# A change to a kernel

A Trainium2 kernel in raw Bass. Each change is traced through the code before it is run; then its result is given, and at the end why.

## The inputs

The reference program's inputs, by name, type and shape:

~~~text
x: float32 [64, 256, 256]
ctx_768: float32 [64, 120, 192]
L0_xattn_Wq: float32 [256, 256]
L0_xattn_Wk: float32 [192, 256]
L0_xattn_Wv: float32 [192, 256]
L0_xattn_Wo: float32 [256, 256]
L0_xattn_bo: float32 [256]
L0_ffn_ln1_g: float32 [256]
L0_ffn_ln1_b: float32 [256]
L0_ffn_w1: float32 [1024, 256]
L0_ffn_b1: float32 [1024]
L0_ffn_ln2_g: float32 [1024]
L0_ffn_ln2_b: float32 [1024]
L0_ffn_w2: float32 [256, 1024]
L0_ffn_b2: float32 [256]
~~~

## The kernel

This version passes the check below. Parts that the changes do not touch are left out, as marked.

~~~python
from contextlib import ExitStack
import numpy as np
import concourse.bass as bass
from concourse import mybir
P = 128
ALU = mybir.AluOpType
ACT = mybir.ActivationFunctionType
AX = mybir.AxisListType
F32 = mybir.dt.float32
F16 = mybir.dt.float16
BF16 = mybir.dt.bfloat16
HEADS = 8
LN_EPS = 1e-5
QMAX = 127.0
CLIP = 1e-5
MAGIC = 12582912.0
HALF_ONE = 1536.0
MAGIC_H = MAGIC + float(0x6600)
def live(b, n):
    return not isinstance(b, int) or 0 <= b < n
def after(eng, sem, count):
    if not (isinstance(count, int) and count <= 0):
        eng.wait_ge(sem, count)
def steps(eng, first, last, skew_first, skew_last, body, unroll=2, aside={}):
    skew_last -= (skew_last - skew_first) % unroll
    for i in range(first, skew_first):
# ... lines 27 to 36 left out
def xattn_ffn(nc, KV, x, x_t, ctx_t_in, wq, wk, wv, wo, bo, ln1_g, ln1_b, w1, b1, ln2_g, ln2_b, w2, b2, out):
    NB, ROWS, D = x.shape
    KP = ctx_t_in.shape[3]
    F = w1.shape[2]
    T = ROWS // P
    C = D // P
    FC = F // P
    HD = D // HEADS
    HC = HEADS // C
    HALF = P // 2
    RB = ROWS // 32
    SCALE = float(HD) ** -0.5
    NBIAS = 6
    b1_rows = nc.dram_tensor("b1_rows", [NBIAS, F], BF16, kind="Internal").ap()
    r_rows = nc.dram_tensor("r_rows", [NB, ROWS], F32, kind="Internal").ap()
    with ExitStack() as ctx:
        def sb(name, shape, dt=F32, scope=ctx):
            return scope.enter_context(nc.sbuf_tensor(name, shape, dt))
        def sem(name):
            return ctx.enter_context(nc.semaphore(name))
        banks = ctx.enter_context(nc.psum_tensor("banks", [P, 8, 512], F32))
        bank = [banks[:, n, :] for n in range(4)]
# ... lines 59 to 62 left out
        ones = sb("ones", [P, P])
        head_map = sb("head_map", [P, C, HC, RB])
        head_row = sb("head_row", [P, C])
        block_row = sb("block_row", [P, RB])
        block_sel = sb("block_sel", [P, RB], F16)
        head_sel = sb("head_sel", [P, C, KP], F16)
        wq_c = sb("wq_c", [P, C, D])
# ... lines 70 to 89 left out
        kv_load = sem("kv_load")
        s_sel = sem("s_sel")
        w_load = sem("w_load")
        b1_load = sem("b1_load")
        rows_load = sem("rows_load")
        bias_stored = sem("bias_stored")
        bias_load = sem("bias_load")
        b2_done = sem("b2_done")
        s_const = sem("s_const")
        bias_clear = sem("bias_clear")
        r_spread = sem("r_spread")
        r_spread_ps = sem("r_spread_ps")
        r_first = sem("r_first")
        s_id = sem("s_id")
        s_map = sem("s_map")
        s_head = sem("s_head")
        wq_sum = sem("wq_sum")
        wq_centred = sem("wq_centred")
        mag_done = sem("mag_done")
# ... lines 109 to 116 left out
        xt_loaded = [sem(f"xt_loaded{p}") for p in range(2)]
# ... lines 118 to 120 left out
        r_stored = [sem(f"r_stored{p}") for p in range(2)]
        r_loaded = [sem(f"r_loaded{p}") for p in range(2)]
# ... lines 123 to 126 left out
        kvq_ps = sem("kvq_ps")
        q_done = sem("q_done")
# ... lines 129 to 171 left out
        q_p = proj[:, :, 512 - ROWS:512]
# ... lines 173 to 252 left out
        xt = sb("xt", [P, 2, C, ROWS], scope=early_mem)
        x_sq = sb("x_sq", [P, 2, T, D], BF16, scope=early_mem)
        x1_sq = sb("x1_sq", [P, 2, T, D], BF16, scope=early_mem)
        r_bc = sb("r_bc", [P, 2, ROWS], scope=early_mem)
# ... lines 257 to 290 left out
        y2_last = [bank[3][:, 0:D], pair_a[:, 0, 0:D]]
        g_t_last_words = g_t_last[:, :, :, :].rearrange("p t f n -> p t (f n)").bitcast(F32)
        g_t_words = g_t[:, :, :, :].rearrange("p t f n -> p t (f n)").bitcast(F32)
        y2_p = bank[2].rearrange("p (t n) -> p t n", t=T)
        y2_tiles = [y2_p[:, t, :] for t in range(T)]
        biast_p = bank[3][:, 512 - P:512]
        u_p = [pair_a.rearrange("p a n -> p (a n)"), pair_b.rearrange("p a n -> p (a n)")]
        A0, L0, L1 = -5, 28, NB - 5
        FFN_L0, FFN_L1, FFN_END = 8, NB - 3, NB + 3
        N_CONST = 7
        SPLIT = (0, (NB - 12) // 2, NB - 12, NB)
        W_STEP = 4
        def left(b):
            return min(b, NB) if isinstance(b, int) else b
        with nc.Block() as block:
            @block.sync
            def _(sp):
                def load_rows():
                    for dst, src in ((g1_bc, ln1_g), (b1n_bc, ln1_b), (b2_bc, b2)):
                        sp.dma_start(dst[:, :], src.rearrange("(a n) -> a n", a=1).to_broadcast([P, D])).then_inc(rows_load, 16)
                def load_bias():
                    sp.dma_start(b1_cols[:, :], b1.rearrange("(p n) -> p n", p=P)).then_inc(b1_load, 16)
                def load_weight(n):
                    part = slice(n % 4 * F * C // 4, (n % 4 + 1) * F * C // 4)
                    raw, src = ((w1_raw, w1), (w2_raw, w2))[n // 4]
                    sp.dma_start(raw[:, :, :].rearrange("p a n -> p (a n)")[:, part],
                                 src.rearrange("p a n -> p (a n)")[:, part]).then_inc(w_load, 16)
                def store_bias():
                    sp.wait_ge(s_b1, 4)
                    for row, parts in ((0, 3), (3, 2), (5, 1)):
                        sp.dma_start(b1_rows[row:row + parts].rearrange("r (p n) -> p r n", p=P),
                                     b1_part[:, 0:parts, :]).then_inc(bias_stored, 16)
                def place_bias():
                    sp.wait_ge(bias_stored, 16 * 3)
                    for k in range(HC):
                        sp.dma_start(bias_mov[32 * k:32 * k + NBIAS, :], b1_rows[:, :]).then_inc(bias_load, 16)
                def load_last():
                    sp.dma_start(wo_sb[:, :, :], wo.rearrange("(c p) n -> p c n", p=P)).then_inc(s_load, 16)
                    sp.dma_start(bo_bc[:, :], bo.rearrange("(a n) -> a n", a=1).to_broadcast([P, D])).then_inc(s_load, 16)
                def load_gains():
                    sp.wait_ge(x_ssq, NB * T)
                    for dst, src in ((g2_bc, ln2_g), (b2n_bc, ln2_b)):
                        sp.wait_ge(kvq_ps, NB)
                        sp.dma_start(dst[:, :], src.rearrange("(a n) -> a n", a=1).to_broadcast([P, F])).then_inc(gains_loaded, 16)
                aside = {-3: load_last, 0: load_rows, W_STEP - 1: load_bias, W_STEP + 9: store_bias, W_STEP + 13: place_bias, NB - 1: load_gains}
                aside.update({W_STEP + n: (lambda n=n: load_weight(n)) for n in range(8)})
                def store_r(b, q):
                    sp.wait_ge(r_done, b + 1)
                    sp.dma_start(r_rows[b].rearrange("(p t) -> p t", t=T), x_r[:, q, :]).then_inc(r_stored[q], 16)
                def turn_rows(b, r):
                    sp.wait_ge(hq_cast, b + 1)
                    sp.dma_start(h_t[:, b, :, :], hq[:, r, :, :].rearrange("p t n -> p (t n)"), transpose=True).then_inc(turned[r], 16)
                def load_turned(b, q):
                    after(sp, q_done, b - 1)
                    sp.dma_start(ctx_t[:, q, :, :], ctx_t_in[b]).then_inc(ctx_loaded[q], 16)
                    after(sp, h_centred, b - 6)
                    sp.dma_start(xt[:, q, :, :], x_t[b]).then_inc(xt_loaded[q], 16)
                def attn(i, n):
                    p, q = n % 2, 1 - n % 2
                    b = i - 5
                    if live(b, NB):
                        turn_rows(b, (n + 3) % 4)
                    b = i + 5
                    if isinstance(i, int) and i == -3:
                        load_turned(0, 0)
                        load_turned(1, 1)
                    if live(b, NB):
                        after(sp, x_ssq, (b - 1) * T)
                        sp.dma_start(x_in[:, q, :, :], x[b].rearrange("(t p) n -> p t n", p=P)).then_inc(x_loaded[q], 16)
                    b = i + 3
                    if live(b, NB) and not (isinstance(i, int) and i <= -2):
                        load_turned(b, q)
                    b = i + 2
                    if live(b, NB) and not (isinstance(b, int) and b == 0):
                        after(sp, q_done, b - 1)
                        sp.wait_ge(r_stored[p], i * 8 + 16 + 8 * p)
                        sp.dma_start(r_bc[:, p, :], r_rows[b].rearrange("(a n) -> a n", a=1).to_broadcast([P, ROWS])).then_inc(r_loaded[p], 16)
                    b, r = i - 1, (n + 3) % 4
                    if live(b, NB):
                        after(sp, x1_stored[r], (b - r) * 4)
                        sp.dma_start(xr[:, r, :, :], x[b].rearrange("(t p) n -> p t n", p=P)).then_inc(xr_loaded[r], 16)
                    b, r = i - 4, n
                    if live(b, NB):
                        sp.wait_ge(b2_done, b + 1)
                        sp.dma_start(out[b].rearrange("(t p) n -> p t n", p=P), xr[:, r, :, :]).then_inc(x1_stored[r], 16)
                    b = i + 3
                    if isinstance(i, int) and i == -3:
                        store_r(1, 1)
                    elif live(b, NB) and not (isinstance(i, int) and i == -2):
                        store_r(b, q)
                steps(sp, A0, NB + 5, L0, L1, attn, 4, aside)
                for r in range(4):
                    sp.wait_ge(x1_stored[r], NB * 4)
                sp.wait_ge(bias_load, 16 * HC)
                def store_last(b, t, count):
                    sp.wait_ge(last_out, count)
                    sp.dma_start(out[b].rearrange("(t p) n -> p t n", p=P)[:, t, :], res[:, b % 4, t, :]).then_inc(last_stored, 16)
# ... lines 388 to 392 left out
            def _(pool):
                for n, m in enumerate((ident_h, ident_b)):
                    pool.memset(m[:, :], 0.0).then_inc(s_id, 1)
                    pool.wait_ge(s_id, 2 * n + 1)
                    pool.affine_select(out=m[:, :], in_=m[:, :], compare_op=ALU.not_equal, fill=1.0,
                                       base=0, pattern=[[-1, P]], channel_multiplier=1).then_inc(s_id, 1)
                for m, value in ((neg_half, -0.5), (eps_t, LN_EPS), (inv_d3, 1.0 / D ** 3),
                                 (var_mul, (1.0 + LN_EPS) / D), (var_add, LN_EPS * LN_EPS)):
                    pool.memset(m[:, :], value).then_inc(s_const, 1)
                pool.memset(head_map[:, :, :, :], 0.0).then_inc(s_map, 1)
                pool.wait_ge(s_map, 1)
                pool.affine_select(out=head_map[:, :, :, :], in_=head_map[:, :, :, :], compare_op=ALU.not_equal, fill=1.0,
                                   base=0, pattern=[[-RB, C], [-32, HC], [-1, RB]], channel_multiplier=1).then_inc(s_map, 1)
                pool.wait_ge(s_const, N_CONST)
                def bias_here():
                    pool.wait_ge(s_load, 16 * 2)
                def weight_part(n):
                    m, part = n // 2, n % 2
                    raw = (w1_raw, w2_raw)[m][:, :, :].rearrange("p a n -> p (a n)")[:, part * C * F // 2:(part + 1) * C * F // 2]
                    return m, raw
                def round_weight(n):
                    m, raw = weight_part(n)
                    pool.wait_ge(mean_done, 2)
                    pool.wait_ge(h_affine, W_STEP + 12 + 2 * n)
                    pool.tensor_scalar(raw, raw, w_inv[:, m:m + 1], MAGIC, ALU.mult, ALU.add).then_inc(w_rounded, 1)
                def clamp_weight(n):
                    m, raw = weight_part(n)
                    pool.wait_ge(w_rounded, n + 1)
                    pool.wait_ge(h_affine, W_STEP + 13 + 2 * n)
                    pool.tensor_scalar(raw, raw, MAGIC + 1.0, MAGIC - 1.0, ALU.min, ALU.max).then_inc(w_clamped, 1)
                weight_steps = {W_STEP + 14 + 2 * n: (lambda n=n: round_weight(n)) for n in range(4)}
                weight_steps.update({W_STEP + 15 + 2 * n: (lambda n=n: clamp_weight(n)) for n in range(4)})
                def split_scales(m):
# ... lines 426 to 430 left out
                    pool.wait_ge(bias_clear, 1)
                    pool.tensor_copy(bias_row[:, v, :, 0:3], h_inv[:, v, :].unsqueeze(3).to_broadcast([P, n, T, 3])).then_inc(split_chain, 1)
                    pool.wait_ge(split_chain, k + 1)
                    pool.tensor_tensor(h_res[:, v, :], h_inv[:, v, :], bias_row[:, v, :, 0], ALU.subtract).then_inc(split_chain, 1)
                    pool.wait_ge(split_chain, k + 2)
                    pool.tensor_copy(bias_row[:, v, :, 3:5], h_res[:, v, :].unsqueeze(3).to_broadcast([P, n, T, 2])).then_inc(split_chain, 1)
                def split_rest(m):
                    v = slice(SPLIT[m], SPLIT[m + 1])
# ... lines 439 to 445 left out
                def clear_bias():
                    pool.memset(bias_row[:, :, :, :], 0.0).then_inc(bias_clear, 1)
                split_steps = {NB - 6: lambda: split_scales(0), NB - 5: lambda: split_rest(0),
                               NB - 4: lambda: split_scales(1), NB - 3: lambda: split_rest(1)}
                aside = {-2: clear_bias, -1: bias_here, 1: lambda: pool.wait_ge(rows_load, 16 * 3)}
                def add_bo(b, r):
                    pool.wait_ge(xr_loaded[r], (b - r) * 4 + 16)
                    pool.tensor_tensor(xr[:, r, :, :], xr[:, r, :, :], bo_bc[:, :].unsqueeze(1).to_broadcast([P, T, D]),
                                       ALU.add).then_inc(xr_done, 1)
                def add_b2(b, r):
                    pool.wait_ge(h_centred, b + 1)
                    pool.tensor_tensor(xr[:, r, :, :], xr[:, r, :, :], b2_bc[:, :].unsqueeze(1).to_broadcast([P, T, D]),
                                       ALU.add).then_inc(b2_done, 1)
                def quantise(b, r):
                    q = r % 2
# ... lines 461 to 474 left out
                def attn(i, n):
                    p, q = n % 2, 1 - n % 2
                    b = i - 3
                    if live(b, NB):
                        scale_rows(b, q)
                    b = i + 3
                    if live(b, NB):
                        pool.wait_ge(x_ssq, b * T + T)
                        pool.tensor_tensor(x_var[:, q, :], x_dev[:, q, :], inv_d3[:, :], ALU.mult).then_inc(r_chain, 1)
                        pool.wait_ge(r_chain, b * 2 + 1)
                        pool.tensor_tensor(x_ve[:, q, :], x_var[:, q, :], eps_t[:, :], ALU.add).then_inc(r_chain, 1)
                        pool.wait_ge(r_chain, b * 2 + 2)
                        after(pool, r_stored[q], (b - q) * 8 - 16 * (1 - q))
                        if isinstance(b, int) and b == 2:
                            pool.wait_ge(r_spread, 1)
                        pool.tensor_tensor(x_r[:, q, :], x_ve[:, q, :], neg_half[:, 0:T], ALU.pow).then_inc(r_done, 1)
                    if isinstance(i, int) and i in weight_steps:
                        weight_steps[i]()
                    if isinstance(i, int) and i in split_steps:
                        split_steps[i]()
                    if isinstance(i, int) and i == NB - 1:
                        pool.wait_ge(h_affine, NB - 3)
                        add_bo(NB - 2, 2)
                    b = i - 3
                    if live(b, NB):
                        quantise(b, (n + 1) % 4)
                    if live(b, NB - 4):
                        add_b2(b, (n + 1) % 4)
                    b = i - 1
                    if live(b, NB - 2):
                        add_bo(b, (n + 3) % 4)
                def store(b, r):
                    pool.wait_ge(out_done, b * T + T)
                    pool.dma_start(out[b].rearrange("(t p) n -> p t n", p=P), res[:, r, :, :],
                                   accum_op=ALU.add).then_inc(stored[r], 16)
                def out_scale(b, r):
                    pool.tensor_tensor(g_dq[:, r, :], g_max[:, r, :], w_out[:, 0:1].to_broadcast([P, T]),
                                       ALU.mult).then_inc(gdq_done, 1)
                def quantise_rows(t, r):
                    p = r % 2
                    pool.tensor_scalar(gn[r][:, t, :], gn[r][:, t, :], g_qs[:, p, t:t + 1], MAGIC_H,
                                       ALU.mult, ALU.add).then_inc(gq_done, 1)
                def ffn(j, n):
                    p, q = n % 2, 1 - n % 2
# ... lines 519 to 537 left out
                def power(b, m):
                    pool.wait_ge(h_affine, b - 1)
                    pool.wait_ge(last_ve, b - NB + 3)
                    pool.tensor_tensor(f_r[:, m % 2, :], f_ve[:, m % 2, :], neg_half[:, 0:T], ALU.pow).then_inc(f_r_done, 1)
# ... lines 542 to 571 left out
                store(NB - 5, 3)
                pool.wait_ge(last_max, T)
                out_scale(NB - 1, 3)
                store(NB - 4, 0)
                store(NB - 3, 1)
                for r in range(4):
                    pool.wait_ge(stored[r], NB * 4 if r < 2 else NB * 4 - 16)
            @block.vector
            def _(dve):
                dve.memset(ones[:, :], 1.0).then_inc(s_const, 1)
                dve.memset(neg_one[:, :], -HALF_ONE).then_inc(s_const, 1)
                dve.memset(nm_part[:, :, :], 0.0).then_inc(s_sel, 1)
                dve.wait_ge(s_sel, 1)
                dve.wait_ge(wq_sum, 1)
                dve.wait_ge(wq_load, 16)
                for c in range(C):
                    dve.scalar_tensor_tensor(out=wq_c[:, c, :], in0=bank[1][:, 0:D], scalar=-1.0 / D, in1=wq_sb[:, c, :],
                                             op0=ALU.mult, op1=ALU.add).then_inc(wq_centred, 1)
                dve.wait_ge(s_id, 2)
                dve.wait_ge(r_done, 1)
                dve.tensor_tensor(r_diag[:, :, :], ident_h[:, :].unsqueeze(2).to_broadcast([P, P, T]),
                                  x_r[:, 0, :].unsqueeze(1).to_broadcast([P, P, T]), ALU.mult).then_inc(r_spread, 1)
                dve.wait_ge(s_map, 2)
                dve.tensor_reduce(head_row[:, :], head_map[:, :, :, :], AX.XY, ALU.add).then_inc(s_head, 1)
                dve.tensor_reduce(block_row[:, :], head_map[:, :, :, :].rearrange("p c j b -> p b c j"), AX.XY, ALU.add).then_inc(s_head, 1)
                dve.wait_ge(s_head, 2)
                dve.tensor_copy(head_sel[:, :, :], head_row[:, :].unsqueeze(2).to_broadcast([P, C, KP])).then_inc(s_head, 1)
                dve.tensor_copy(block_sel[:, :], block_row[:, :]).then_inc(s_head, 1)
                dve.wait_ge(s_head, 4)
                def rows_here():
                    dve.wait_ge(rows_load, 16 * 3)
                def mean_magnitude():
                    dve.wait_ge(mag_sum, 1)
                    dve.tensor_scalar(w_mean[:, :], bank[0][:, 0:2], 1.0 / (F * D), CLIP, ALU.mult, ALU.max).then_inc(mean_done, 1)
                    dve.wait_ge(mean_done, 1)
                    dve.reciprocal(w_inv[:, :], w_mean[:, :]).then_inc(mean_done, 1)
                    dve.tensor_scalar(w_out[:, :], w_mean[:, 1:2], 1.0 / QMAX, None, ALU.mult).then_inc(w_out_done, 1)
# ... lines 609 to 617 left out
                def invert_scales(n):
                    v = slice(SPLIT[n], SPLIT[n + 1])
                    if n == 2:
                        dve.wait_ge(hq_done, SPLIT[n + 1])
                        dve.tensor_scalar(h_dq[:, v, :], h_dq[:, v, :], w_mean[:, 0:1], None, ALU.mult).then_inc(scale_done, 1)
                    dve.wait_ge(scale_done, n + 1)
                    dve.reciprocal(h_inv[:, v, :], h_dq[:, v, :]).then_inc(scale_inv, 1)
                def split_last():
                    v = slice(SPLIT[2], SPLIT[3])
                    n = SPLIT[3] - SPLIT[2]
                    dve.wait_ge(scale_inv, 3)
                    dve.tensor_copy(bias_row[:, v, :, 0:3], h_inv[:, v, :].unsqueeze(3).to_broadcast([P, n, T, 3])).then_inc(last_split, 1)
                    dve.wait_ge(last_split, 1)
                    dve.tensor_tensor(h_res[:, v, :], h_inv[:, v, :], bias_row[:, v, :, 0], ALU.subtract).then_inc(last_split, 1)
                    dve.wait_ge(last_split, 2)
                    dve.tensor_copy(bias_row[:, v, :, 3:5], h_res[:, v, :].unsqueeze(3).to_broadcast([P, n, T, 2])).then_inc(last_split, 1)
                    dve.wait_ge(last_split, 3)
                    dve.tensor_tensor(h_res2[:, v, :], h_res[:, v, :], bias_row[:, v, :, 3], ALU.subtract).then_inc(last_split, 1)
# ... lines 636 to 640 left out
                def largest(b):
                    after(dve, nmt_ps, b)
                    dve.wait_ge(raw_ps, b + 1)
                    dve.tensor_reduce(nm_part[:, :, 0:C * RB], blocks_p, AX.X, ALU.max, negate=True,
                                      apply_transpose=True).then_inc(max_done, 1)
                def add_y(b, r):
                    dve.wait_ge(xr_done, b + 1)
                    dve.wait_ge(y_ps, b + 1)
                    dve.tensor_tensor(xr[:, r, :, :], y_p, xr[:, r, :, :], ALU.add).then_inc(x1_done, 1)
                def smallest(b, turned_maxima):
                    dve.wait_ge(nmt_ps, b + 1)
                    dve.tensor_reduce(nm_row[:, :], turned_maxima.rearrange("p (k r) -> p r k", r=32), AX.X, ALU.min).then_inc(min_done, 1)
                    after(dve, sc_ps, b)
                    dve.wait_ge(min_done, b + 1)
                    dve.tensor_tensor(nm_t[:, :, :], nm_row[:, :].unsqueeze(1).to_broadcast([P, RB, 32]),
                                      block_sel[:, :].unsqueeze(2).to_broadcast([P, RB, 32]), ALU.mult).then_inc(nmt_done, 1)
                def weigh(b, p):
                    after(dve, y_ps, b - 1)
                    dve.wait_ge(o_ps, b + 1)
                    dve.wait_ge(inv_done, b + 1)
                    dve.tensor_tensor(o_t[:, p, :, :], o_p, inv_sum[:, :, :], ALU.mult).then_inc(on_done, 1)
                def attn(i, n):
                    p, q = n % 2, 1 - n % 2
                    r1, r2 = (n + 1) % 4, (n + 2) % 4
                    if isinstance(i, int) and i == -1:
                        largest(0)
                        smallest(0, nmt_first_p)
                    elif live(i, NB) and not (isinstance(i, int) and i == 0):
                        largest(i)
                    if live(i, NB) and not (isinstance(i, int) and i == 0):
                        smallest(i, nmt_second_p if isinstance(i, int) and i == 1 else nmt_p)
                    if isinstance(i, int) and i in pieces:
                        pieces[i]()
                    b = i - 2
                    if live(b, NB) and not (isinstance(i, int) and i == NB - 1):
                        add_y(b, r2)
                    b = i - 3
                    if live(b, NB):
                        after(dve, hq_cast, b - 3)
                        dve.wait_ge(x1_ssq, b * T + T)
                        for t in range(T):
                            last = dve.scalar_tensor_tensor(out=h[:, r1, t, :], in0=xr[:, r1, t, :],
                                                            scalar=f_mean[:, q, t:t + 1], in1=g1_bc[:, :],
                                                            op0=ALU.subtract, op1=ALU.mult)
                        last.then_inc(h_centred, 1)
                        dve.wait_ge(f_r_done, b + 1)
                        dve.wait_ge(h_centred, b + 1)
                        for t in range(T):
                            last = dve.scalar_tensor_tensor(out=h[:, r1, t, :], in0=h[:, r1, t, :],
                                                            scalar=f_r[:, q, t:t + 1], in1=b1n_bc[:, :],
                                                            op0=ALU.mult, op1=ALU.add)
                        last.then_inc(h_affine, 1)
                        if isinstance(i, int) and i == NB - 1:
                            add_y(NB - 3, r2)
                        dve.wait_ge(h_affine, b + 1)
                        dve.tensor_reduce(h_max[:, q, :], h[:, r1, :, :], AX.X, ALU.max,
                                          apply_absolute_value=True).then_inc(h_maxed, 1)
                        after(dve, hq_done, b - 1)
                        dve.wait_ge(h_maxed, b + 1)
                        dve.tensor_scalar(h_cl[:, q, :], h_max[:, q, :], CLIP, 1.0 / QMAX,
                                          ALU.max, ALU.mult).then_inc(h_clipped, 1)
                        dve.wait_ge(h_clipped, b + 1)
                        dve.reciprocal(h_qs[:, q, :], h_cl[:, q, :]).then_inc(h_scaled, 1)
                    b = i + 2
                    if live(b, NB):
                        after(dve, raw_ps, b - 1)
                        if isinstance(b, int) and b == 0:
                            dve.wait_ge(r_first, 1)
                        else:
                            dve.wait_ge(r_loaded[p], (b + p) * 8)
                        dve.wait_ge(kvq_ps, b + 1)
                        dve.tensor_tensor(q_t[:, p, :, :].rearrange("p m (t n) -> p m t n", t=T),
                                          q_p.rearrange("p m (t n) -> p m t n", t=T),
                                          r_bc[:, p, :].rearrange("p (n t) -> p t n", t=T).unsqueeze(1).to_broadcast([P, C, T, P]),
                                          ALU.mult).then_inc(q_done, 1)
                    b = i - 1
                    if live(b, NB):
                        weigh(b, q)
                def invert_largest(j, n):
                    p = n % 2
                    after(dve, gqs_done, j - 1)
                    dve.wait_ge(g_maxed, j + 1)
                    dve.reciprocal(g_inv[:, p, :], g_max[:, n, :]).then_inc(g_inverted, 1)
# ... lines 724 to 832 left out
                dve.wait_ge(last_qs, T)
                dve.tensor_scalar(gn[3][:, 1, :], gn[3][:, 1, :], g_qs[:, 1, 1:2], MAGIC_H, ALU.mult, ALU.add).then_inc(last_quant, 1)
                def add_residual(b, t, r, y):
                    dve.scalar_tensor_tensor(out=res[:, r, t, :], in0=y[t], scalar=g_dq[:, r, t:t + 1],
                                             in1=xr[:, r, t, :], op0=ALU.mult, op1=ALU.add).then_inc(last_out, 1)
                dve.wait_ge(b2_done, NB)
                dve.wait_ge(stored[2], (NB - 4) * 4)
# ... lines 840 to 848 left out
            def _(act):
# ... lines 850 to 871 left out
                def scale_rows(n):
                    v = slice(SPLIT[n], SPLIT[n + 1])
                    act.wait_ge(mean_done, 1)
                    act.wait_ge(hq_done, SPLIT[n + 1])
                    act.activation(h_dq[:, v, :], h_dq[:, v, :], ACT.Copy, scale=w_mean[:, 0:1]).then_inc(scale_done, 1)
                aside[NB - 8] = lambda: scale_rows(0)
                aside[NB - 7] = lambda: scale_rows(1)
                def cast_rows(b, r):
                    act.wait_ge(hq_done, b + 1)
                    after(act, turned[r], (b - r) * 4)
                    act.activation(hq[:, r, :, :], h[:, r, :, :], ACT.Copy, bias=-MAGIC).then_inc(hq_cast, 1)
# ... lines 883 to 893 left out
                def logarithms(b):
                    act.wait_ge(sum_ps, b + 1)
                    act.activation(log_sum[:, :, :], sum_p, ACT.Ln).then_inc(log_done, 1)
                def inverses(b):
                    after(act, on_done, b)
                    act.wait_ge(log_done, b + 1)
                    act.activation(inv_sum[:, :, :], log_sum[:, :, :], ACT.Exp, scale=-1.0).then_inc(inv_done, 1)
                def exponentials(b, p, banks_):
                    after(act, o_ps, b - 1)
                    act.wait_ge(sc_ps, b + 1)
                    for j in banks_:
                        act.activation(probs[:, p, j, :, :], sc_p[0:KV, j, :, :], ACT.Exp, scale=SCALE).then_inc(probs_done, 1)
                def copy_keys_values(b, p, r):
                    after(act, raw_ps, b - 1)
                    act.wait_ge(kvq_ps, b + 1)
                    act.wait_ge(q_done, b + 1)
                    act.activation(k_t[:, p, :, :], k_p, ACT.Copy).then_inc(k_done, 1)
                    after(act, o_ps, b - 3)
                    act.activation(v_sb[:, r, :], v_p, ACT.Copy).then_inc(v_done, 1)
                def copy_first_scales():
                    act.wait_ge(r_spread_ps, 1)
                    act.activation(r_bc[:, 0, :], r_first_p, ACT.Copy).then_inc(r_first, 1)
                aside[-3] = copy_first_scales
                def attn(i, n):
                    p, q = n % 2, 1 - n % 2
                    if live(i + 1, NB):
                        copy_keys_values(i + 1, q, (n + 1) % 4)
                    if isinstance(i, int) and i == 0:
                        exponentials(0, 0, range(HC))
                    if live(i - 1, NB):
                        logarithms(i - 1)
                        inverses(i - 1)
                    if live(i - 4, NB):
                        cast_rows(i - 4, n % 4)
                    b = i + 4
                    if live(b, NB):
                        after(act, r_chain, 2 * b - 3)
                        act.wait_ge(x_loaded[p], (b - p) * 8 + 16)
                        for t in range(T):
                            act.activation(x_sq[:, p, t, :], x_in[:, p, t, :], ACT.Copy,
                                           accum_out=x_sum[:, p, t:t + 1]).then_inc(x_summed, 1)
                        for t in range(T):
                            act.wait_ge(x_summed, b * T + t + 1)
                            act.activation(x_sq[:, p, t, :], x_in[:, p, t, :], ACT.Square, scale=-float(D),
                                           bias=x_sum[:, p, t:t + 1], accum_out=x_dev[:, p, t:t + 1]).then_inc(x_ssq, 1)
                    if isinstance(i, int) and i == NB - 1:
                        bias_turned(0, 0)
                    if live(i, NB) and not (isinstance(i, int) and i == 0):
                        exponentials(i, p, range(HC))
                    if live(i - 2, NB):
                        row_statistics(i - 2, p, (n + 2) % 4)
                def deviation(b, t, p):
                    act.wait_ge(gelu_done, b * T + t + 1)
                    act.activation(g_dev[:, t, :], g[:, p, t, :], ACT.Square, scale=-float(F),
                                   bias=g_sum[:, p, t:t + 1], accum_out=g_ssq[:, p, t:t + 1]).then_inc(ssq_done, 1)
                def gelu(b, t, p):
                    act.wait_ge(u_ps, b * T + t + 1)
                    act.activation(g[:, p, t, :], u_p[t], ACT.Gelu, scale=h_dq[:, b, t:t + 1],
                                   accum_out=g_sum[:, p, t:t + 1]).then_inc(gelu_done, 1)
                def mean(b, p):
                    act.wait_ge(gelu_done, b * T + T)
                    act.activation(g_nm[:, p, :], g_sum[:, p, :], ACT.Copy, scale=-1.0 / F).then_inc(gnm_done, 1)
                def deviations(b, p):
                    deviation(b, 0, p)
                    mean(b, p)
                    second_deviation(b, p)
                def second_deviation(b, p):
                    deviation(b, 1, p)
                    after(act, gr_done, b - 1)
                    act.wait_ge(ssq_done, b * T + T)
                    act.activation(g_ve[:, p, :], g_ssq[:, p, :], ACT.Copy, scale=1.0 / F ** 3, bias=LN_EPS).then_inc(gve_done, 1)
                def bias_turned(b, p):
                    act.wait_ge(bt_ps, b + 2)
                    after(act, u_ps, (b - 2) * T)
                    act.activation(bias_st[:, p, :], biast_p, ACT.Copy).then_inc(bt_done, 2)
                def quant_scale(b, r):
                    p = r % 2
                    after(act, gq_done, (b - 1) * T)
                    act.wait_ge(g_inverted, b + 1)
                    act.activation(g_qs[:, p, :], g_inv[:, p, :], ACT.Copy, scale=QMAX).then_inc(gqs_done, 1)
                def gelus_turned(b):
                    for t in range(T):
                        act.wait_ge(gt_ps, b * T + t + 1)
                        after(act, y2_ps, b)
                        act.activation(g_t_words[:, t, :], gt_words[:, t, :], ACT.Copy).then_inc(gt_done, 1)
                def residual(b, t, r):
                    act.wait_ge(y2_ps, b + 1)
                    act.wait_ge(gdq_done, b + 1)
                    if t == 0:
                        after(act, stored[r], (b - r) * 4)
                    act.activation(res[:, r, t, :], y2_p[:, t, :], ACT.Copy, scale=g_dq[:, r, t:t + 1]).then_inc(out_done, 1)
# ... lines 985 to 1005 left out
                def copy_weight_sum():
                    act.wait_ge(w2s_ps, 1)
                    act.activation(w2_sum[:, :], w2s_p, ACT.Copy).then_inc(w2_summed, 1)
# ... lines 1009 to 1036 left out
                gelus_turned(NB - 2)
                for t in range(T):
                    act.wait_ge(gt_ps, (NB - 1) * T + t + 1)
                    act.activation(g_t_last_words[:, t, :], gt_words[:, t, :], ACT.Copy).then_inc(gt_done, 1)
            @block.tensor
            def _(pe):
                low, high = slice(0, HALF), slice(HALF, P)
                def strip(j):
                    return slice(32 * j, 32 * j + 32)
                pe.wait_ge(s_const, N_CONST)
                pe.wait_ge(wq_load, 16)
                for c in range(C):
                    last = pe.matmul(bank[1][:, 0:D], ones[:, :], wq_sb[:, c, :], start=(c == 0), stop=(c == C - 1))
                last.then_inc(wq_sum, 1)
                pe.wait_ge(s_id, 4)
                pe.wait_ge(kv_load, 16 * 4)
                pe.wait_ge(wq_centred, C)
                def row_maps():
                    pe.wait_ge(s_head, 4)
                def last_loads():
                    pe.wait_ge(s_load, 16 * 2)
                def sum_magnitudes():
                    pe.wait_ge(mag_done, 4)
                    pe.wait_ge(x1_done, W_STEP + 11)
                    for n in range(2):
                        last = pe.matmul(bank[0][:, 0:2], ones[:, :], w_abs[:, n, :], start=(n == 0), stop=(n == 1))
                    last.then_inc(mag_sum, 1)
                def sum_weights():
                    pe.wait_ge(tern_done, 4)
                    pe.wait_ge(min_done, NB - 1)
                    pe.wait_ge(q_done, NB)
                    pe.wait_ge(v_done, NB)
                    for f in range(FC):
                        last = pe.matmul(w2s_p, ident_b[:, :], w2_t[:, f, :], start=(f == 0), stop=(f == FC - 1))
                    last.then_inc(w2s_ps, 1)
                aside = {-2: row_maps, 0: last_loads, W_STEP + 12: sum_magnitudes}
                def rows_up(b, n):
                    pe.wait_ge(bt_done, b + 2 - n % 2)
                    if isinstance(b, int) and b < 6:
                        pe.wait_ge(turned[n], 16 * (b // 4) + 16)
                    for t in range(T):
                        after(pe, gelu_done, (b - 1) * T + t + 1)
                        for m in range(F // 512):
                            cols = slice(m * 512, (m + 1) * 512)
                            for c in range(C):
                                pe.matmul(u_p[t][:, cols], h_t[:, b, t * C + c, :], w1_t[:, c, cols],
                                          start=(c == 0), stop=False, skip_group_check=True)
                    for m in range(F // 512):
                        for t in range(T):
                            k = 32 * (T * (n % 2) + t)
                            cols = slice(m * 512, (m + 1) * 512)
                            last = pe.matmul(u_p[t][:, cols], bias_st[k:k + NBIAS, n // 2, :],
                                             bias_mov[k:k + NBIAS, cols], start=False, stop=True, skip_group_check=True)
                    last.then_inc(u_ps, T)
# ... lines 1091 to 1101 left out
                def turn_bias(b):
                    after(pe, bt_done, b)
                    pe.matmul(biast_p, bias_row[:, bass.ds(b, 2), :, :].rearrange("p b t n -> p (b t n)"), ident_b[:, :],
                              start=True, stop=True).then_inc(bt_ps, 2)
                def turn_gelus(b, t, r):
                    after(pe, gt_done, (b - 1) * T + t + 1)
                    for f in range(FC):
                        last = pe.transpose(gt_p[:, t, f, :], gn_half[r][:, t, 2 * f * P:2 * (f + 1) * P:2], ident_h[:, :])
                    last.then_inc(gt_ps, 1)
                def rows_down(b, t, y, turned_rows, first):
                    pe.wait_ge(gt_done, b * T + t + 1)
                    for f in range(FC):
                        pe.matmul(y[t], turned_rows[:, t, f, :], w2_t[:, f, :],
                                  start=(first and f == 0), stop=False, skip_group_check=True)
# ... lines 1116 to 1142 left out
                def scores(b, p):
                    after(pe, probs_done, 4 * b)
                    pe.wait_ge(q_done, b + 1)
                    pe.wait_ge(k_done, b + 1)
                    for c in range(C):
# ... lines 1148 to 1151 left out
                def turn_first_minima():
                    pe.wait_ge(max_done, 1)
                    pe.transpose(nmt_first_p, nm_part[:, :, :].rearrange("p j n -> p (j n)"), ident_h[:, :]).then_inc(nmt_ps, 1)
                def turn_second_minima():
                    pe.wait_ge(log_done, 1)
                    pe.wait_ge(max_done, 2)
                    pe.transpose(nmt_second_p, nm_part[:, :, :].rearrange("p j n -> p (j n)"), ident_h[:, :]).then_inc(nmt_ps, 1)
                def spread_first_scales():
                    pe.wait_ge(r_spread, 1)
                    pe.matmul(r_first_p, ones[:, :], r_diag[:, :, :].rearrange("p n t -> p (n t)"),
                              start=True, stop=True).then_inc(r_spread_ps, 1)
                def turn_minima(b):
                    pe.wait_ge(q_done, left(b + 2))
                    pe.wait_ge(v_done, left(b + 2))
                    if isinstance(b, int) and b == NB - 1:
                        pe.wait_ge(bt_done, 2)
                    pe.wait_ge(max_done, b + 1)
                    pe.transpose(nmt_p, nm_part[:, :, :].rearrange("p j n -> p (j n)"), ident_h[:, :]).then_inc(nmt_ps, 1)
                def shift(b):
                    pe.wait_ge(nmt_done, b + 1)
                    for c in range(C):
                        for j in range(HC):
                            last = pe.matmul(sc_p[:, j, c, :], head_sel[strip(j), c, :],
                                             nm_t[strip(j), :, :].rearrange("p b r -> p (b r)"),
                                             start=False, stop=(c == C - 1), skip_group_check=True)
                    last.then_inc(sc_ps, 1)
# ... lines 1178 to 1203 left out
                def keys(b, p):
                    after(pe, k_done, b)
                    pe.matmul(k_p[:, 0, :], w_kv[low, 2, 0:P], ctx_t[low, p, 1, :],
                              start=True, stop=False, skip_group_check=True)
                    pe.matmul(v_p, ctx_t[high, p, 1, 0:KV], w_kv[high, 2, :], start=False, stop=True)
                    pe.matmul(k_p[:, 1, :], w_kv[low, 2, P:D], ctx_t[low, p, 1, :],
                              start=False, stop=False, skip_group_check=True)
                    for m in range(C):
                        pe.matmul(k_p[:, m, :], w_kv[:, 0, m * P:(m + 1) * P], ctx_t[:, p, 0, :],
                                  start=False, stop=(m == C - 1), skip_group_check=True)
                def queries(b, p):
                    pe.wait_ge(xt_loaded[p], (b - p) * 8 + 16)
                    for m in range(C):
                        for c in range(C):
                            last = pe.matmul(q_p[:, m, :], wq_c[:, c, m * P:(m + 1) * P],
                                             xt[:, p, c, :], start=(c == 0), stop=(c == C - 1))
                    last.then_inc(kvq_ps, 1)
                def project_tile(b, t, p):
                    if t == 0:
                        pe.wait_ge(log_done, left(b + 2))
                        pe.wait_ge(on_done, b + 1)
                    for c in range(C):
                        last = pe.matmul(y_p[:, t, :], o_t[:, p, c, t * P:(t + 1) * P],
                                         wo_sb[:, c, :], start=(c == 0), stop=(c == C - 1))
                    if t == T - 1:
                        last.then_inc(y_ps, 1)
                def project(b, p):
                    for t in range(T):
                        project_tile(b, t, p)
                def attn(i, n):
                    p, q = n % 2, 1 - n % 2
                    if isinstance(i, int) and i == -1:
                        scores(0, 0)
                    elif live(i, NB) and not (isinstance(i, int) and i == 0):
                        scores(i, p)
                    if live(i - 1, NB):
                        sums(i - 1, q)
                        values(i - 1, (n + 3) % 4)
                    if isinstance(i, int) and i == NB - 1:
                        pe.wait_ge(split_chain, 5)
                        pe.wait_ge(w2_summed, 1)
                        turn_bias(0)
                    if live(i - 2, NB):
                        project_tile(i - 2, 0, p)
                    if live(i, NB) and not (isinstance(i, int) and i <= 1):
                        turn_minima(i)
                    if live(i - 2, NB) and not (isinstance(i, int) and i == NB - 1):
                        project_tile(i - 2, 1, p)
                    if live(i + 2, NB):
                        first_values(i + 2, p)
                    if live(i, NB) and not (isinstance(i, int) and i <= 1):
                        shift(i)
                    if isinstance(i, int) and i == 1:
                        turn_second_minima()
                    if live(i + 2, NB):
                        keys(i + 2, p)
                        if isinstance(i, int) and i == 1:
                            shift(1)
                        if isinstance(i, int) and i == -2:
                            spread_first_scales()
                        if isinstance(i, int) and i == -1:
                            turn_first_minima()
                        queries(i + 2, p)
                    if isinstance(i, int) and i == -1:
                        shift(0)
                    if isinstance(i, int) and i == NB - 2:
                        sum_weights()
                    if isinstance(i, int) and i == NB - 1:
                        project_tile(i - 2, 1, p)
                    if isinstance(i, int) and i == NB - 1:
                        pe.wait_ge(bias_load, 16 * HC)
                        pe.wait_ge(bt_done, 2)
                        pe.wait_ge(turned[0], 16)
                        pe.wait_ge(probs_done, 4 * i + 2)
                        first_rows_up(0)
# ... lines 1279 to 1313 left out
INS = ["x", "x_t", "ctx_t", "L0_xattn_Wq", "L0_xattn_Wk", "L0_xattn_Wv", "L0_xattn_Wo", "L0_xattn_bo",
# ... lines 1315 to 1328 left out
def kernel(**inputs):
# ... lines 1330 to 1334 left out
    for name in INS:
        a = np.ascontiguousarray(laid[name])
        arrays[f"in_{name}"] = a
        args.append(nc.dram_tensor(f"in_{name}", a.shape, mybir.dt.from_np(a.dtype), kind="ExternalInput").ap())
    out = nc.dram_tensor("out", inputs["x"].shape, F32, kind="ExternalOutput").ap()
# ... lines 1340 to 1343 left out
~~~

## The check

Each version is built for the chip and then run in the instruction-level simulator with its race detector on. The run must end, and the outputs must be finite and agree with the reference within bounds. A version can fail by a data race, a semaphore race, a deadlock, NaN or inf, wrong values, a read of memory that it has not written, or a refusal by the build. The simulator fills memory that was never written with NaN and refuses most reads of bytes that still belong to an earlier tile. The race detector takes semaphore waits and drains, with what follows from them, as order. Queue order serves between TensorE's matmuls and transposes, except in the row-tile case below; on another engine it does not order a compute instruction's write after an earlier compute instruction's read, whatever the distance. It also counts as data races, when nothing orders them, two engines on one PSUM bank and 32-partition quadrant, reads included; two matmuls from different row tiles of one tiling mode into one bank and quadrant; and two Pool instructions in which different Q7 cores both read or both write the same 16 partitions, the cores being counted from each operand's start partition. A wait on an engine's compute instruction covers its earlier compute instructions. Most reads of SBUF or PSUM bytes last written under another tensor's name are refused, padding included.

## Change 1, to the kernel above

~~~diff
--- before.py
+++ after.py
@@ -96,6 +96,7 @@
         bias_load = sem("bias_load")
         b2_done = sem("b2_done")
         s_const = sem("s_const")
+        ones_set = sem("ones_set")
         bias_clear = sem("bias_clear")
         r_spread = sem("r_spread")
         r_spread_ps = sem("r_spread_ps")
@@ -297,7 +298,8 @@
         u_p = [pair_a.rearrange("p a n -> p (a n)"), pair_b.rearrange("p a n -> p (a n)")]
         A0, L0, L1 = -5, 28, NB - 5
         FFN_L0, FFN_L1, FFN_END = 8, NB - 3, NB + 3
-        N_CONST = 7
+        N_CONST = 6
+        WARM = 9
         SPLIT = (0, (NB - 12) // 2, NB - 12, NB)
         W_STEP = 4
         def left(b):
@@ -345,15 +347,22 @@
                     sp.dma_start(ctx_t[:, q, :, :], ctx_t_in[b]).then_inc(ctx_loaded[q], 16)
                     after(sp, h_centred, b - 6)
                     sp.dma_start(xt[:, q, :, :], x_t[b]).then_inc(xt_loaded[q], 16)
+                def load_scales(b, p):
+                    after(sp, q_done, b - 1)
+                    sp.wait_ge(r_stored[p], (b - p) * 8 + 16)
+                    sp.dma_start(r_bc[:, p, :], r_rows[b].rearrange("(a n) -> a n", a=1).to_broadcast([P, ROWS])).then_inc(r_loaded[p], 16)
                 def attn(i, n):
                     p, q = n % 2, 1 - n % 2
                     b = i - 5
                     if live(b, NB):
                         turn_rows(b, (n + 3) % 4)
                     b = i + 5
+                    if isinstance(i, int) and i == -4:
+                        load_turned(0, 0)
                     if isinstance(i, int) and i == -3:
-                        load_turned(0, 0)
                         load_turned(1, 1)
+                    if isinstance(i, int) and i == -1:
+                        load_scales(1, 1)
                     if live(b, NB):
                         after(sp, x_ssq, (b - 1) * T)
                         sp.dma_start(x_in[:, q, :, :], x[b].rearrange("(t p) n -> p t n", p=P)).then_inc(x_loaded[q], 16)
@@ -361,10 +370,8 @@
                     if live(b, NB) and not (isinstance(i, int) and i <= -2):
                         load_turned(b, q)
                     b = i + 2
-                    if live(b, NB) and not (isinstance(b, int) and b == 0):
-                        after(sp, q_done, b - 1)
-                        sp.wait_ge(r_stored[p], i * 8 + 16 + 8 * p)
-                        sp.dma_start(r_bc[:, p, :], r_rows[b].rearrange("(a n) -> a n", a=1).to_broadcast([P, ROWS])).then_inc(r_loaded[p], 16)
+                    if live(b, NB) and not (isinstance(b, int) and b <= 1):
+                        load_scales(b, p)
                     b, r = i - 1, (n + 3) % 4
                     if live(b, NB):
                         after(sp, x1_stored[r], (b - r) * 4)
@@ -578,9 +585,15 @@
                     pool.wait_ge(stored[r], NB * 4 if r < 2 else NB * 4 - 16)
             @block.vector
             def _(dve):
-                dve.memset(ones[:, :], 1.0).then_inc(s_const, 1)
+                dve.memset(ones[:, :], 1.0).then_inc(ones_set, 1)
                 dve.memset(neg_one[:, :], -HALF_ONE).then_inc(s_const, 1)
                 dve.memset(nm_part[:, :, :], 0.0).then_inc(s_sel, 1)
+                dve.wait_ge(s_map, 2)
+                dve.tensor_reduce(head_row[:, :], head_map[:, :, :, :], AX.XY, ALU.add).then_inc(s_head, 1)
+                dve.tensor_reduce(block_row[:, :], head_map[:, :, :, :].rearrange("p c j b -> p b c j"), AX.XY, ALU.add).then_inc(s_head, 1)
+                dve.wait_ge(s_head, 2)
+                dve.tensor_copy(head_sel[:, :, :], head_row[:, :].unsqueeze(2).to_broadcast([P, C, KP])).then_inc(s_head, 1)
+                dve.tensor_copy(block_sel[:, :], block_row[:, :]).then_inc(s_head, 1)
                 dve.wait_ge(s_sel, 1)
                 dve.wait_ge(wq_sum, 1)
                 dve.wait_ge(wq_load, 16)
@@ -591,12 +604,6 @@
                 dve.wait_ge(r_done, 1)
                 dve.tensor_tensor(r_diag[:, :, :], ident_h[:, :].unsqueeze(2).to_broadcast([P, P, T]),
                                   x_r[:, 0, :].unsqueeze(1).to_broadcast([P, P, T]), ALU.mult).then_inc(r_spread, 1)
-                dve.wait_ge(s_map, 2)
-                dve.tensor_reduce(head_row[:, :], head_map[:, :, :, :], AX.XY, ALU.add).then_inc(s_head, 1)
-                dve.tensor_reduce(block_row[:, :], head_map[:, :, :, :].rearrange("p c j b -> p b c j"), AX.XY, ALU.add).then_inc(s_head, 1)
-                dve.wait_ge(s_head, 2)
-                dve.tensor_copy(head_sel[:, :, :], head_row[:, :].unsqueeze(2).to_broadcast([P, C, KP])).then_inc(s_head, 1)
-                dve.tensor_copy(block_sel[:, :], block_row[:, :]).then_inc(s_head, 1)
                 dve.wait_ge(s_head, 4)
                 def rows_here():
                     dve.wait_ge(rows_load, 16 * 3)
@@ -916,10 +923,10 @@
                 aside[-3] = copy_first_scales
                 def attn(i, n):
                     p, q = n % 2, 1 - n % 2
+                    if isinstance(i, int) and i == 0:
+                        exponentials(0, 0, range(HC))
                     if live(i + 1, NB):
                         copy_keys_values(i + 1, q, (n + 1) % 4)
-                    if isinstance(i, int) and i == 0:
-                        exponentials(0, 0, range(HC))
                     if live(i - 1, NB):
                         logarithms(i - 1)
                         inverses(i - 1)
@@ -1043,14 +1050,17 @@
                 low, high = slice(0, HALF), slice(HALF, P)
                 def strip(j):
                     return slice(32 * j, 32 * j + 32)
-                pe.wait_ge(s_const, N_CONST)
+                pe.wait_ge(ones_set, 1)
+                for n in range(WARM):
+                    pe.matmul(bank[2][:, 0:P], ones[:, :], ones[:, :], start=True, stop=True)
                 pe.wait_ge(wq_load, 16)
                 for c in range(C):
                     last = pe.matmul(bank[1][:, 0:D], ones[:, :], wq_sb[:, c, :], start=(c == 0), stop=(c == C - 1))
                 last.then_inc(wq_sum, 1)
-                pe.wait_ge(s_id, 4)
                 pe.wait_ge(kv_load, 16 * 4)
-                pe.wait_ge(wq_centred, C)
+                def other_constants():
+                    pe.wait_ge(s_const, N_CONST)
+                    pe.wait_ge(s_id, 4)
                 def row_maps():
                     pe.wait_ge(s_head, 4)
                 def last_loads():
@@ -1069,7 +1079,7 @@
                     for f in range(FC):
                         last = pe.matmul(w2s_p, ident_b[:, :], w2_t[:, f, :], start=(f == 0), stop=(f == FC - 1))
                     last.then_inc(w2s_ps, 1)
-                aside = {-2: row_maps, 0: last_loads, W_STEP + 12: sum_magnitudes}
+                aside = {-3: other_constants, -2: row_maps, 0: last_loads, W_STEP + 12: sum_magnitudes}
                 def rows_up(b, n):
                     pe.wait_ge(bt_done, b + 2 - n % 2)
                     if isinstance(b, int) and b < 6:
@@ -1211,13 +1221,19 @@
                     for m in range(C):
                         pe.matmul(k_p[:, m, :], w_kv[:, 0, m * P:(m + 1) * P], ctx_t[:, p, 0, :],
                                   start=False, stop=(m == C - 1), skip_group_check=True)
+                def query_part(b, m, p):
+                    if m == 0:
+                        if isinstance(b, int) and b == 0:
+                            pe.wait_ge(wq_centred, C)
+                        pe.wait_ge(xt_loaded[p], (b - p) * 8 + 16)
+                    for c in range(C):
+                        last = pe.matmul(q_p[:, m, :], wq_c[:, c, m * P:(m + 1) * P],
+                                         xt[:, p, c, :], start=(c == 0), stop=(c == C - 1))
+                    if m == C - 1:
+                        last.then_inc(kvq_ps, 1)
                 def queries(b, p):
-                    pe.wait_ge(xt_loaded[p], (b - p) * 8 + 16)
                     for m in range(C):
-                        for c in range(C):
-                            last = pe.matmul(q_p[:, m, :], wq_c[:, c, m * P:(m + 1) * P],
-                                             xt[:, p, c, :], start=(c == 0), stop=(c == C - 1))
-                    last.then_inc(kvq_ps, 1)
+                        query_part(b, m, p)
                 def project_tile(b, t, p):
                     if t == 0:
                         pe.wait_ge(log_done, left(b + 2))
@@ -1263,9 +1279,11 @@
                             spread_first_scales()
                         if isinstance(i, int) and i == -1:
                             turn_first_minima()
-                        queries(i + 2, p)
-                    if isinstance(i, int) and i == -1:
-                        shift(0)
+                            query_part(1, 0, 1)
+                            shift(0)
+                            query_part(1, 1, 1)
+                        else:
+                            queries(i + 2, p)
                     if isinstance(i, int) and i == NB - 2:
                         sum_weights()
                     if isinstance(i, int) and i == NB - 1:
~~~

### Trace

1. The diff, in order.
 - New semaphore `ones_set`.
 - `N_CONST` goes from 7 to 6; `WARM = 9` is new.
 - SP: `load_scales(b, p)` is factored out with a new `r_stored[p]` wait; `load_turned(0, 0)` moves from i = -3 to -4; `load_scales(1, 1)` moves earlier within i = -1.
 - DVE: the `ones` memset counts on `ones_set`; the `head_row`/`block_row`/`head_sel`/`block_sel` group moves ahead of the `wq_sum` wait.
 - ACT: `exponentials(0, ...)` goes ahead of `copy_keys_values(1, ...)` at i = 0.
 - PE: waits `ones_set`; nine matmuls into `bank[2][:, 0:P]`; the `s_const`/`s_id` waits move to an aside at -3; the `wq_centred` wait moves to the first query part; `queries` is split and `shift(0)` goes between its halves for b = 1.

2. Does `N_CONST = 6` match? Pool's loop increments `s_const` five times (`neg_half`, `eps_t`, `inv_d3`, `var_mul`, `var_add`) and DVE's `neg_one` adds one: 6 in all. A wait for 6 needs every increment, so no subset can meet it. In the printed code only PE matmuls read `ones`, behind `pe.wait_ge(ones_set, 1)`. Any `s_const` wait in ACT's omitted lines cannot be seen.

3. Are the warm matmuls legal and harmless? Both operands are the [128, 128] fp32 `ones`, set by DVE before `ones_set`. The output is 128 fp32 columns, 512 bytes, within bank 2. PE is bank 2's only user at that point. Later PE groups there follow in PE order, and the Trainium skill's PSUM page says matmuls start and complete in program order. `start=True` on the later groups clears the written bits. Nothing found.

4. Can the late `wq_centred` wait let PE write bank 1 while DVE reads `bank[1][:, 0:D]`? At i = -2 PE now runs `first_values(0, 0)` (its body omitted) and `keys(0, 0)` before the wait. `keys` writes `k_p` and `v_p`, whose definitions are omitted.
 The waits give hints: `turn_minima` needs `q_done`, `v_done` and, at NB-1, `bt_done`, and `biast_p` is in `bank[3]`. `sum_magnitudes` uses `bank[0]` after `x1_done`, so `y_p` appears to be there. That points to `proj` in banks 2 and 3, away from bank 1.
 `spread_first_scales` waits `r_spread`, a DVE instruction later than the centring, so it is ordered. `wq_c` itself is first read by `query_part(0, 0, 0)`, after `pe.wait_ge(wq_centred, C)`. No conflict shows, though the exact bank is an inference.

5. Does the DVE move create a cycle? `dve.wait_ge(s_map, 2)` needs two Pool instructions that come before `pool.wait_ge(s_const, N_CONST)`, and Pool waits on nothing from DVE before them. DVE's own `neg_one` memset is ahead of the new wait. The `s_head` 2 wait travels with the copies and the wait for 4 remains. This closes.

6. SP, `load_turned(0, 0)` at i = -4: `after(sp, q_done, -1)` and `after(sp, h_centred, -6)` emit nothing. One increment per buffer still occurs, in slot 0, so `xt_loaded[0]` reads 16 for b = 0. Sound.

7. SP, the scale loads. The old wait was `sp.wait_ge(r_stored[p], i * 8 + 16 + 8 * p)` with b = i + 2, which is 8b + 8p. The new one is `(b - p) * 8 + 16`, which is 8b - 8p + 16. With p = 1 both give 8b + 8: for b = 1, 16; for b = 3, 32. With p = 0 the old gives 8b and the new 8b + 16: for b = 2, 16 against 32; for b = 4, 32 against 48. The even case differs, so the question is what `r_stored[0]` can hold.

8. Counting `r_stored[0]`. Its only printed increments come from `store_r`. At i = -3, where b = 0, the code runs `store_r(1, 1)` in place of a store of block 0. At i = -2 nothing is stored. At i = -1 `store_r(2, 0)` runs, so `r_stored[0]` becomes 16. At i = 0 `store_r(3, 1)` brings `r_stored[1]` to 32. At i = 1 `store_r(4, 0)` brings `r_stored[0]` to 32.
 Block 0 is never stored: its scales reach `r_bc` through `spread_first_scales` and `copy_first_scales`. So after even block b the count is 8b, not 8b + 16.
 Pool agrees: `after(pool, r_stored[q], (b - q) * 8 - 16 * (1 - q))` asks 16 at b = 4, q = 0, meaning store 2 alone. So does Pool's extra `r_spread` wait at b = 2, which guards the buffer that no store guarded.

9. Could the wait be met later? At i = 0, p = 0, `live(2, NB)` and not b <= 1, so `load_scales(2, 0)` runs. It emits `after(sp, q_done, 1)`, which is satisfiable, then `sp.wait_ge(r_stored[0], 32)`.
 At that moment only `store_r(2, 0)` has been issued, for 16. The next increment is `store_r(4, 0)` in SP's own step i = 1, behind this wait in the same instruction stream. No other printed engine increments `r_stored[0]`.
 SP waits on an instruction it has not reached, on every schedule. Block 2's `r_bc` load never issues, so DVE stops at `dve.wait_ge(r_loaded[p], (b + p) * 8)` with b = 2, 16 needed, and PE and ACT stop behind `q_done`.

10. The remaining hunks. At i = -1 `load_scales(1, 1)` waits `r_stored[1]` 16, met by `store_r(1, 1)` at i = -3. ACT's `exponentials(0)` needs `sc_ps` 1 from `shift(0)`, which PE issues after `query_part(1, 0, 1)` and which needs only `nmt_done` 1. DVE produces that through `largest(0)` and `smallest(0)` without ACT's block-1 copies, so no cycle. `kvq_ps` still rises once per block, on the part m = 1.

11. Weighing. The changed wait for even blocks counts a store of block 0 that does not exist, and it blocks SP at i = 0, certainly and early. Another doubt, the bank under `first_values` and `keys`, points to no overlap. The forecast is a hang.

Verdict before the run: it deadlocks (chance of passing: 3 in 100).

### Result

The version deadlocked.

~~~text
DeadlockException: Deadlock detected!
simulate(): machine quiescent with 10 timeline(s) still parked — deadlock:
  Core 0: SP waits for an instruction of its own.
  The program has branches, so an instruction said to be still to come may never run.
  Core 0: SP is stuck at I-82 (DMACopy, kernel.py:353): r_stored0 (Sem143) is 16 and must be >= 32. SP I-98 (DMACopy, kernel.py:341) would add 16, but comes 11 instructions after this wait, on the same engine; 17 more instructions would add to it.
  Core 0: DVE is stuck at I-2244 (EventSemaphore, just before kernel.py:719): r_loaded0 (Sem145) is 0 and must be >= 16. SP I-82 (DMACopy, kernel.py:353) would add 16, but SP is stuck at it; 18 more instructions would add to it.
  Core 0: PL is stuck at I-977 (TensorTensor, kernel.py:460): xr_loaded0 (Sem135) is 0 and must be >= 16. SP I-96 (DMACopy, kernel.py:378) would add 16, but comes 10 instructions after I-82, where SP is stuck; 9 more instructions would add to it.
  Core 0: ACT is stuck at I-4054 (Activation, kernel.py:917): q_done (Sem152) is 2 and must be >= 3. DVE I-2245 (TensorTensor, kernel.py:719) would add 1, but comes 1 instruction after I-2244, where DVE is stuck
~~~

## Trying a fix

Step 9, on step 8's count: SP's message has `r_stored0` at 16 against 32, the result of `(b - p) * 8 + 16` at b = 2. Its next increment stands 11 instructions later on SP. A repair must restore 8b + 8p, since block 0 is never stored.

~~~diff
--- before.py
+++ after.py
@@ -350,5 +350,5 @@
                 def load_scales(b, p):
                     after(sp, q_done, b - 1)
-                    sp.wait_ge(r_stored[p], (b - p) * 8 + 16)
+                    sp.wait_ge(r_stored[p], (b + p) * 8)
                     sp.dma_start(r_bc[:, p, :], r_rows[b].rearrange("(a n) -> a n", a=1).to_broadcast([P, ROWS])).then_inc(r_loaded[p], 16)
                 def attn(i, n):
~~~

For b = 1, 2, 3, 4 the wait asks 16, 16, 32, 32, each met by that block's own `store_r`, earlier on SP, and it matches DVE's `r_loaded` count. The other `(b - p) * 8 + 16` waits count buffers that include block 0 and stay. The hang hid the rest of the change: the bank DVE reads before `wq_centred`, and whether PE's steps reach the aside at -3, rest on left-out lines. Both look sound, so a pass is likely. Chance of passing: 85 in 100.

The patched version passed the check.

The run confirms the restored threshold and, for the check only, the rest of the change; the patched version was not run on a chip. The patch cures the fault, adds no order beyond what the scale load needs, and gives up nothing of the change. "The hang hid the rest of the change" is too wide: `q_done` at 2 shows that PE had passed the `wq_centred` wait and that DVE had scaled the queries of blocks 0 and 1. The bank and PE's aside at -3 were guesses at left-out lines.

## Why change 1 failed

A wait may ask only for increments that can come without it. Here the count follows from the SP code, which stores no scales for block 0, so `r_stored[0]` runs one store behind a buffer that counts every block. Before the change `i * 8 + 16 + 8 * p` allowed for that: it asked for the store of the block being loaded, already issued by SP. A chip would hang too (not run): the Trainium skill's page on debugging hangs names unsatisfiable semaphore waits as a cause.

The trace in hindsight. The forecast of a hang was right, and steps 7 to 9 decided it. Step 4 rested on an inference about the banks of `k_p` and `v_p` and on the omitted `first_values`; step 2 left ACT's omitted lines open. The patched version keeps those parts of the change and passed, which settles both doubts for the check only.

To carry over. When a semaphore threshold is rewritten into a tidier formula, evaluate old and new for each parity and count the increments that can come without the wait, allowing for any special-cased block that skips its increment.
